# A change to a kernel

A Trainium2 kernel in Tile for eight cores. Each change is traced through the code before it is run; then its result is given, and at the end why.

## The inputs

From the reference program:

~~~python
kernel_name = 'mk_flamingo_gated_d1_seqx_r8_89dc6f'
~~~

The reference program's inputs, by name, type and shape, before any split over the cores:

~~~text
x: bfloat16 [8, 100, 256]
ctx_2048: bfloat16 [8, 1444, 256]
g_xattn: bfloat16 [1]
g_ffn: bfloat16 [1]
L0_xattn_Wq: bfloat16 [256, 2048]
L0_xattn_Wk: bfloat16 [256, 2048]
L0_xattn_Wv: bfloat16 [256, 2048]
L0_xattn_Wo: bfloat16 [2048, 256]
L0_ffn_gate_w: bfloat16 [64, 256]
L0_ffn_w_gate: bfloat16 [64, 176, 256]
L0_ffn_w_up: bfloat16 [64, 176, 256]
L0_ffn_w_down: bfloat16 [64, 256, 176]
L0_ffn_sh_gate: bfloat16 [352, 256]
L0_ffn_sh_up: bfloat16 [352, 256]
L0_ffn_sh_down: bfloat16 [256, 352]
~~~

## The kernel

This version passes the check below.

~~~python
import math
import concourse.bass as bass
import concourse.tile as tile
from concourse import mybir
from concourse.masks import make_identity
F32 = mybir.dt.float32
BF16 = mybir.dt.bfloat16
ACT = mybir.ActivationFunctionType
ALU = mybir.AluOpType
AX = mybir.AxisListType
CORES = ("core_a", "core_b", "hbm")
S, D, NK, H, HD = 100, 256, 1444, 16, 128
E, F, EL, FS = 64, 176, 8, 352
CAP = 150
KT = 12
KLAST = NK - 11 * 128
GH = 4
GN = GH * S
FT = EL * F // 128
HI = 1e18
LN_HI = math.log(HI)
SPLIT = ((0, 64), (64, 36))
def input_shard_spec():
    return {
        "x": (CORES, None, None),
        "ctx_2048": (CORES, None, None),
        "L0_ffn_w_gate": (CORES, None, None),
        "L0_ffn_w_up": (CORES, None, None),
        "L0_ffn_w_down": (CORES, None, None),
    }
def kernel(tc, ins, outs):
    nc = tc.nc
    out = outs[0]
    with (
        tc.sbuf_pool(name="big", bufs=1) as big,
        tc.sbuf_pool(name="work", bufs=2) as work,
        tc.psum_pool(name="ps_s", bufs=4) as ps_s,
        tc.psum_pool(name="ps_o", bufs=1) as ps_o,
        tc.psum_pool(name="ps_m", bufs=2) as ps_m,
    ):
        x_sb = big.tile([S, D], BF16, name="x_sb")
        ctx = big.tile([128, KT, D], BF16, name="ctx")
        ctx_d = ins["ctx_2048"][0]
        wq = [big.tile([128, 2, 512], BF16, name=f"wq{g}") for g in range(4)]
        wk0 = big.tile([128, 2, 512], BF16, name="wk0")
        wkT = [big.tile([128, GH, D], BF16, name=f"wkT{i}") for i in range(4)]
        wv = big.tile([128, 2, H * HD], BF16, name="wv")
        wo = big.tile([128, H, D], BF16, name="wo")
        wq_d = ins["L0_xattn_Wq"][:, :].rearrange("(k p) n -> p k n", p=128)
        wk_d = ins["L0_xattn_Wk"][:, :].rearrange("(k p) n -> p k n", p=128)
        wv_d = ins["L0_xattn_Wv"][:, :].rearrange("(k p) n -> p k n", p=128)
        wo_d = ins["L0_xattn_Wo"][:, :].rearrange("(h p) n -> p h n", p=128)
        def cols(g):
            return slice(g * 512, (g + 1) * 512)
        def ctx_load(eng, a, b):
            eng.dma_start(ctx[:, a:b, :], ctx_d[a * 128 : b * 128, :].rearrange("(k p) d -> p k d", p=128))
        ones = big.tile([128, 512], BF16, name="ones")
        nc.vector.memset(ones[:, 0:128], 1.0)
        nc.vector.memset(ones[:, 128:512], 1.0)
        nc.vector.memset(ctx[32:64, 11, :], 0.0)
        nc.vector.memset(ctx[64:128, 11, :], 0.0)
        nc.sync.dma_start(x_sb[:], ins["x"][0])
        nc.scalar.dma_start(wk0[:], wk_d[:, :, cols(0)])
        nc.sync.dma_start(wq[0][:], wq_d[:, :, cols(0)])
        ctx_load(nc.scalar, 0, 4)
        nc.scalar.preload_act_table_set("natural_log_exp_and_others")
        ctx_load(nc.sync, 4, 8)
        ctx_load(nc.sync, 8, 11)
        nc.sync.dma_start(ctx[0:KLAST, 11, :], ctx_d[11 * 128 : NK, :])
        for g in range(1, 4):
            nc.sync.dma_start_transpose(wkT[g][:], ins["L0_xattn_Wk"][:, cols(g)])
            nc.sync.dma_start(wq[g][:], wq_d[:, :, cols(g)])
            if g == 1:
                gsc = big.tile([128, 2], BF16, name="gsc")
                nc.sync.dma_start(gsc[:, 0:1], ins["g_xattn"][:].unsqueeze(0).to_broadcast([128, 1]))
                nc.sync.dma_start(gsc[:, 1:2], ins["g_ffn"][:].unsqueeze(0).to_broadcast([128, 1]))
                nc.sync.dma_start(wv[:, :, 0:1024], wv_d[:, :, 0:1024])
                nc.sync.dma_start(wo[:, 0:8, :], wo_d[:, 0:8, :])
        nc.sync.dma_start(wv[:, :, 1024:2048], wv_d[:, :, 1024:2048])
        nc.sync.dma_start(wo[:, 8:16, :], wo_d[:, 8:16, :])
        wgT = big.tile([128, 2, EL * F], BF16, name="wgT")
        wuT = big.tile([128, 2, EL * F], BF16, name="wuT")
        wd = big.tile([128, 2, EL * F], BF16, name="wd")
        shgT = big.tile([128, 2, FS], BF16, name="shgT")
        shuT = big.tile([128, 2, FS], BF16, name="shuT")
        shd = big.tile([128, 2, FS], BF16, name="shd")
        gwb = big.tile([128, 2, E], BF16, name="gwb")
        for m in range(2):
            nc.sync.dma_start(
                wd[:, m, :].rearrange("p (e f) -> p e f", e=EL),
                ins["L0_ffn_w_down"][:, m * 128 : (m + 1) * 128, :].rearrange("e p f -> p e f"),
            )
        nc.sync.dma_start(shd[:], ins["L0_ffn_sh_down"][:, :].rearrange("(k p) f -> p k f", p=128))
        nc.sync.dma_start_transpose(gwb[:], ins["L0_ffn_gate_w"][:, :])
        for t, nm in ((wgT, "L0_ffn_w_gate"), (wuT, "L0_ffn_w_up")):
            nc.sync.dma_start_transpose(t[:], ins[nm][:, :, :].rearrange("e f d -> (e f) d"))
        for t, nm in ((shgT, "L0_ffn_sh_gate"), (shuT, "L0_ffn_sh_up")):
            nc.sync.dma_start_transpose(t[:], ins[nm][:, :])
        eps = big.tile([S, 1], F32, name="eps")
        nc.gpsimd.memset(eps[:], 1e-5)
        mhalf = big.tile([S, 1], F32, name="mhalf")
        nc.gpsimd.memset(mhalf[:], -0.5)
        idf = big.tile([128, 128], F32, name="idf")
        idb = big.tile([128, 128], BF16, name="idb")
        make_identity(nc, idb[:])
        nc.gpsimd.tensor_copy(idf[:], idb[:])
        onef = big.tile([128, 1], F32, name="onef")
        nc.vector.memset(onef[:], 1.0)
        pre = big.tile([1, 1], F32, name="pre")
        ctxT = big.tile([128, 2, KT * 128], BF16, name="ctxT")
        qkT = big.tile([128, 2, H * S], BF16, name="qkT")
        wdT = big.tile([128, FT, D], BF16, name="wdT")
        shdT = big.tile([128, 3, D], BF16, name="shdT")
        gwT = big.tile([128, 2, E], F32, name="gwT")
        xT_k = [big.tile([128, 8, SPLIT[0][1]], BF16, name=f"xT_k{k}") for k in range(2)]
        xT_1 = big.tile([128, 8, 2, SPLIT[1][1]], BF16, name="xT_1")
        w_all = big.tile([E, 2 * S], BF16, name="w_all")
        y_all = [big.tile([128, 8, 2 * n], BF16, name=f"y_all{i}") for i, (_, n) in enumerate(SPLIT)]
        fin_all = big.tile([S, 8, D], BF16, name="fin_all")
        xT_own = big.tile([128, 2, S], BF16, name="xT_own")
        wT_own = big.tile([E, 2 * S], BF16, name="wT_own")
        y_own = [big.tile([128, 8, 2 * n], BF16, name=f"y_own{i}") for i, (_, n) in enumerate(SPLIT)]
        fin_own = big.tile([S, D], BF16, name="fin_own")
        x1 = big.tile([S, D], F32, name="x1")
        cnt = big.tile([1, 4], F32, name="cnt")
        wba = [big.tile([128, 8 * n], BF16, name=f"wba{i}") for i, (_, n) in enumerate(SPLIT)]
        pbuf = [big.tile([128, KT, GN], BF16, name=f"pbuf{i}") for i in range(2)]
        def norm_scale(src, t0=0, n=S):
            st = work.tile([S, 6], F32, name="bnst")
            mv = work.tile([S, 2], F32, name="bnmv")
            rs = work.tile([S, 1], F32, name="bnrs")
            ts_ = slice(t0, t0 + n)
            nc.vector.bn_stats(st[ts_, :], src[ts_, :])
            nc.vector.bn_aggr(mv[ts_, :], st[ts_, :])
            nc.scalar.activation(rs[ts_, :], mv[ts_, 1:2], ACT.Ln, bias=eps[ts_, :])
            nc.scalar.activation(rs[ts_, :], rs[ts_, :], ACT.Exp, scale=-0.5)
            return mv, rs
        def norm_scale_slow(src, t0, n):
            st = work.tile([S, 6], F32, name="bnst")
            mv = work.tile([S, 2], F32, name="bnmv")
            rs = work.tile([S, 1], F32, name="bnrs")
            ts_ = slice(t0, t0 + n)
            nc.vector.bn_stats(st[ts_, :], src[ts_, :])
            nc.vector.bn_aggr(mv[ts_, :], st[ts_, :])
            nc.vector.tensor_scalar(rs[ts_, :], mv[ts_, 1:2], 1e-5, None, ALU.add)
            nc.gpsimd.tensor_tensor(rs[ts_, :], rs[ts_, :], mhalf[ts_, :], ALU.pow)
            return mv, rs
        def norm_apply(src, dst, sc, t0=0, n=S, step=D):
            mv, rs = sc
            ts_ = slice(t0, t0 + n)
            for a in range(0, D, step):
                nc.vector.tensor_scalar(
                    dst[ts_, a : a + step], src[ts_, a : a + step], mv[ts_, 0:1], rs[ts_, :], ALU.subtract, ALU.mult
                )
        def mtile(shape, dt, name):
            return ps_m.tile(shape, dt, name=name, tag="m")
        def otile(i):
            return lambda shape, dt, name: ps_o.tile(shape, dt, name=name, tag=f"ot{i}")
        def stile(shape, dt, name):
            return ps_s.tile(shape, dt, name=name, tag="s")
        cc_cm = tc.collective(
            replica_groups=[list(range(8))],
            shared_outs=[xT_k[0][:], xT_k[1][:], xT_1[:], w_all[:], y_all[0][:], y_all[1][:], fin_all[:]],
            sems=8,
        )
        cpv, cps = nc.vector.tensor_copy, nc.scalar.copy
        ORDER = {mybir.EngineType.PE, mybir.EngineType.Activation, mybir.EngineType.DVE}
        with cc_cm as cc:
            xn = big.tile([S, D], BF16, name="xn")
            norm_apply(x_sb, xn, norm_scale(x_sb))
            for p in pbuf:
                nc.gpsimd.memset(p[32:64, 11, :], 0.0)
                nc.gpsimd.memset(p[64:128, 11, :], 0.0)
            emat = big.tile([E, 8, 128], BF16, name="emat")
            nc.gpsimd.memset(emat[:], 1.0)
            nc.gpsimd.affine_select(
                out=emat[:], in_=emat[:], pattern=[[128, 8], [1, 128]], compare_op=ALU.is_ge, fill=0.0, base=0,
                channel_multiplier=-16,
            )
            nc.gpsimd.affine_select(
                out=emat[:], in_=emat[:], pattern=[[-128, 8], [-1, 128]], compare_op=ALU.is_ge, fill=0.0, base=15,
                channel_multiplier=16,
            )
            before = big.tile([E, E], BF16, name="before")
            nc.gpsimd.memset(before[:], 0.0)
            for r in range(1, 8):
                nc.gpsimd.tensor_add(before[:, 8 * r : E], before[:, 8 * r : E], idb[0:E, 0 : E - 8 * r])
            tri = big.tile([S, S], BF16, name="tri")
            nc.gpsimd.memset(tri[:], 1.0)
            nc.gpsimd.affine_select(
                out=tri[:], in_=tri[:], pattern=[[1, S]], compare_op=ALU.is_ge, fill=0.0, base=0,
                channel_multiplier=-1,
            )
            tg = big.tile([128, 2], F32, name="tg")
            xnT = big.tile([128, 2, S], BF16, name="xnT")
            qT = [None] * 4
            def tanh_g():
                e = big.tile([128, 2], F32, name="tge")
                d = big.tile([128, 2], F32, name="tgd")
                nc.vector.tensor_scalar(e[:], gsc[:], -2.0, None, ALU.mult)
                nc.vector.scalar_tensor_tensor(e[:], gsc[:], 2.0, e[:], ALU.mult, ALU.min)
                nc.scalar.activation(e[:], e[:], ACT.Exp)
                nc.vector.tensor_scalar(d[:], e[:], 1.0, None, ALU.add)
                nc.vector.reciprocal(d[:], d[:])
                nc.vector.tensor_scalar(e[:], e[:], -1.0, 1.0, ALU.mult, ALU.add)
                nc.vector.tensor_mul(d[:], d[:], e[:])
                nc.vector.tensor_scalar(e[:], gsc[:], 0.0, None, ALU.is_ge)
                nc.vector.tensor_scalar(e[:], e[:], 2.0, -1.0, ALU.mult, ALU.add)
                nc.vector.tensor_mul(tg[:], d[:], e[:])
            def warm(n):
                pt = stile([128, 512], F32, "pwarm")
                for i in range(n):
                    nc.tensor.matmul(pt[:, 0:128], ones[:, 0:128], ones[:, 0:128], start=True, stop=True)
            def xn_tr():
                pt = stile([128, 2, 128], BF16, "ptx")
                for k in range(2):
                    nc.tensor.transpose(pt[:, k, 0:S], xn[:, k * 128 : (k + 1) * 128], idb[0:S, 0:S])
                cpv(xnT[:], pt[:, :, 0:S])
            def prep_w(g, cp=cpv, mid=None):
                step = 2 if g == 0 else GH
                for j0 in range(0, GH, step):
                    pw = (stile if g == 0 else mtile)([128, 8, 128], BF16, "pw")
                    for j in range(j0, j0 + step):
                        for k in range(2):
                            nc.tensor.transpose(pw[:, j * 2 + k, :], wk0[:, k, j * HD : (j + 1) * HD], idb[:])
                    cp(
                        wkT[g][:, j0 : j0 + step, :],
                        pw[:, 2 * j0 : 2 * (j0 + step), :].rearrange("p (j k) d -> p j (k d)", k=2),
                    )
                    if mid and j0 == 0:
                        mid()
            def prep_q(g):
                qT[g] = work.tile([128, GN], BF16, name="qT")
                step = 2 if g == 0 else GH
                for j0 in range(0, GH, step):
                    pq = (stile if g == 0 else mtile)([128, GN], F32, "pq")
                    for j in range(j0, j0 + step):
                        for k in range(2):
                            nc.tensor.matmul(
                                pq[:, j * S : (j + 1) * S], wq[g][:, k, j * HD : (j + 1) * HD], xnT[:, k, :],
                                start=(k == 0), stop=(k == 1),
                            )
                    c = slice(j0 * S, (j0 + step) * S)
                    (cpv if j0 == 0 else cps)(qT[g][:, c], pq[:, c])
            def prep_k(g, k, cp=cpv):
                pk = mtile([128, GN], F32, "pk")
                for j in range(GH):
                    w = wkT[g][:, j, :]
                    nc.tensor.matmul(
                        pk[:, j * S : (j + 1) * S], w[:, k * 128 : (k + 1) * 128],
                        qT[g][:, j * S : (j + 1) * S], start=True, stop=True,
                    )
                cp(qkT[:, k, g * GN : (g + 1) * GN], pk[:])
            def ctx_tr(k0, n, cp):
                pt = stile([128, 2, n * 128], BF16, "ptc")
                for j in range(n):
                    for k in range(2):
                        nc.tensor.transpose(
                            pt[:, k, j * 128 : (j + 1) * 128], ctx[:, k0 + j, k * 128 : (k + 1) * 128], idb[:]
                        )
                cp(ctxT[:, :, k0 * 128 : (k0 + n) * 128], pt[:])
            def score(g, kt):
                sc = stile([128, 512], F32, "sc")
                r = 128 if kt < 11 else KLAST
                for k in range(2):
                    nc.tensor.matmul(
                        sc[:, 0:GN], ctxT[:, k, kt * 128 : (kt + 1) * 128],
                        qkT[:, k, g * GN : (g + 1) * GN], start=(k == 0), stop=(k == 1),
                    )
                return nc.scalar.activation(pbuf[g % 2][0:r, kt, :], sc[0:r, 0:GN], ACT.Exp, scale=HD**-0.5)
            ots = {}
            def pv(g, kt):
                if kt == 0:
                    ots[g] = [ps_o.tile([128, 512], F32, name=f"ot{m}") for m in range(2)]
                for m in range(2):
                    nc.tensor.matmul(
                        ots[g][m][:, 0:GN], ctx[:, kt, m * 128 : (m + 1) * 128], pbuf[g % 2][:, kt, :],
                        start=(kt == 0), stop=(kt == KT - 1),
                    )
            s6s, rls, lnls, oTs, uTs = {}, {}, {}, {}, {}
            def den_sum(g):
                p = pbuf[g % 2]
                s6 = work.tile([128, 6, GN], BF16, name="s6", bufs=1)
                nc.vector.tensor_add(s6[:], p[:, 0:6, :], p[:, 6:12, :])
                nc.vector.tensor_add(s6[:, 0:3, :], s6[:, 0:3, :], s6[:, 3:6, :])
                nc.vector.tensor_add(s6[:, 3, :], s6[:, 0, :], s6[:, 1, :])
                nc.vector.tensor_add(s6[:, 4, :], s6[:, 2, :], s6[:, 3, :])
                s6s[g] = s6
            def den_early(g, i):
                p = pbuf[g % 2]
                add = nc.vector.tensor_add
                if i == 2:
                    s6 = s6s[g] = work.tile([128, 4, GN], BF16, name="s6e", bufs=1)
                    add(s6[:, 0:3, :], p[:, 0:3, :], p[:, 3:6, :])
                s6 = s6s[g]
                if i == 3:
                    add(s6[:, 0:2, :], s6[:, 0:2, :], p[:, 6:8, :])
                    add(s6[:, 0, :], s6[:, 0, :], s6[:, 1, :])
                if i == 4:
                    add(s6[:, 3, :], p[:, 8, :], p[:, 9, :])
                    add(s6[:, 2, :], s6[:, 2, :], s6[:, 3, :])
                    add(s6[:, 0, :], s6[:, 0, :], s6[:, 2, :])
                if i == 6:
                    add(s6[:, 3, :], p[:, 10, :], p[:, 11, :])
                    add(s6[:, 1, :], s6[:, 0, :], s6[:, 3, :])
            def den(g):
                pr = mtile([128, GN], F32, "pr")
                nc.tensor.matmul(pr[:], ones[:, 0:128], s6s[g][:, 4 if g < 3 else 1, :], start=True, stop=True)
                lnl = work.tile([128, GN], F32, name="lnl")
                nc.scalar.activation(lnl[:], pr[:], ACT.Ln)
                rls[g] = work.tile([128, GN], F32, name="rl")
                nc.scalar.activation(rls[g][:], lnl[:], ACT.Exp, scale=-1.0)
                lnls[g] = lnl
            def check(g):
                lnl = lnls[g]
                okt = work.tile([1, GN], BF16, name="okt", bufs=1)
                nc.vector.tensor_scalar(okt[:], rls[g][0:1, :], HI, None, ALU.is_le)
                nc.vector.scalar_tensor_tensor(
                    okt[:], lnl[0:1, :], LN_HI, okt[:], ALU.is_le, ALU.mult, accum_out=cnt[:, g : g + 1]
                )
            def evict_o(g):
                oTs[g] = [work.tile([128, GN], BF16, name=f"oT{m}") for m in range(2)]
                cpv(oTs[g][0][:], ots[g][0][:, 0:GN])
                cps(oTs[g][1][:], ots[g][1][:, 0:GN])
            def u_mm(g):
                uTs[g] = work.tile([128, GN], BF16, name="uT")
                pu = mtile([128, GN], F32, "pu")
                for j in range(GH):
                    h = g * GH + j
                    for m in range(2):
                        nc.tensor.matmul(
                            pu[:, j * S : (j + 1) * S], wv[:, m, h * HD : (h + 1) * HD],
                            oTs[g][m][:, j * S : (j + 1) * S], start=(m == 0), stop=(m == 1),
                        )
                nc.vector.tensor_mul(uTs[g][:], pu[:], rls[g][:])
            pxs = {}
            def px_mm(g):
                pxs[g] = mtile([S, D], F32, "px")
                for j in range(GH):
                    nc.tensor.matmul(
                        pxs[g][:], uTs[g][:, j * S : (j + 1) * S], wo[:, g * GH + j, :],
                        start=(j == 0), stop=(j == GH - 1),
                    )
            def px_add(g):
                nc.vector.scalar_tensor_tensor(
                    x1[:], pxs[g][:], tg[0:S, 0:1], x_sb[:] if g == 0 else x1[:], ALU.mult, ALU.add
                )
            def heads(ap):
                return ap.rearrange("p (j t) -> p j t", j=GH)
            def part(hf):
                t0, n = SPLIT[hf]
                return t0, n, slice(t0, t0 + n), slice(0, GH * n)
            def pv_p(hf, kt):
                t0, n, ts_, c = part(hf)
                if kt == 0:
                    if hf == 0:
                        ots[3, 0] = [ps_o.tile([128, 512], F32, name=f"ot{m}") for m in range(2)]
                    else:
                        ots[3, 1] = [stile([128, 512], F32, f"otp{m}") for m in range(2)]
                for m in range(2):
                    nc.tensor.matmul(
                        heads(ots[3, hf][m][:, c]), ctx[:, kt, m * 128 : (m + 1) * 128],
                        heads(pbuf[1][:, kt, :])[:, :, ts_], start=(kt == 0), stop=(kt == KT - 1),
                    )
            def evict_p(hf):
                t0, n, ts_, c = part(hf)
                oTs[3, hf] = [work.tile([128, GN], BF16, name=f"oT{m}") for m in range(2)]
                cpv(oTs[3, hf][0][:, c], ots[3, hf][0][:, c])
                cps(oTs[3, hf][1][:, c], ots[3, hf][1][:, c])
            def u_p(hf):
                t0, n, ts_, c = part(hf)
                uTs[3, hf] = work.tile([128, GN], BF16, name="uT")
                pu = mtile([128, GN], F32, "pu")
                for j in range(GH):
                    h = 3 * GH + j
                    for m in range(2):
                        nc.tensor.matmul(
                            pu[:, j * n : (j + 1) * n], wv[:, m, h * HD : (h + 1) * HD],
                            oTs[3, hf][m][:, j * n : (j + 1) * n], start=(m == 0), stop=(m == 1),
                        )
                nc.vector.tensor_mul(heads(uTs[3, hf][:, c]), heads(pu[:, c]), heads(rls[3][:])[:, :, ts_])
            def px_p(hf):
                t0, n, ts_, c = part(hf)
                pxs[3, hf] = stile([S, D], F32, "pxp")
                for j in range(GH):
                    nc.tensor.matmul(
                        pxs[3, hf][ts_, :], uTs[3, hf][:, j * n : (j + 1) * n], wo[:, 3 * GH + j, :],
                        start=(j == 0), stop=(j == GH - 1),
                    )
            def px_add_p(hf):
                t0, n, ts_, c = part(hf)
                nc.vector.scalar_tensor_tensor(
                    x1[ts_, :], pxs[3, hf][ts_, :], tg[ts_, 0:1], x1[ts_, :], ALU.mult, ALU.add
                )
            def tr_d(t0, cp, mk=stile):
                n = min(4, FT - t0)
                pt = mk([128, 4, 2, 128], BF16, "ptd")
                for j in range(n):
                    for k in range(2):
                        nc.tensor.transpose(
                            pt[:, j, k, :], wd[:, k, :].rearrange("p (c t) -> p c t", t=FT)[:, :, t0 + j], idb[:]
                        )
                def ev(cp):
                    cp(wdT[:, t0 : t0 + n, :], pt[:, 0:n, :, :].rearrange("p j k d -> p j (k d)"))
                if cp is None:
                    return ev
                ev(cp)
            def tr_shd():
                pt = mtile([128, 3, 256], BF16, "pts2")
                for j in range(3):
                    r = 128 if j < 2 else 96
                    for k in range(2):
                        nc.tensor.transpose(
                            pt[0:r, j, k * 128 : (k + 1) * 128], shd[:, k, j * 128 : j * 128 + r], idb[:]
                        )
                def ev(cp):
                    cp(shdT[:, 0:2, :], pt[:, 0:2, :])
                    cp(shdT[0:96, 2, :], pt[0:96, 2, :])
                return ev
            with tc.manual_schedule(engines=ORDER):
                warm(26)
                prep_w(0, cps, xn_tr)
                prep_q(0)
                ctx_tr(0, 2, cpv)
                prep_k(0, 0, cps)
                prep_k(0, 1)
                ctx_tr(2, 2, cps)
                ctx_tr(4, 4, cpv)
                for kt in range(4):
                    score(0, kt)
                score(0, 4)
                score(0, 5)
                ctx_tr(8, 4, cpv)
                prep_q(1)
                score(0, 6)
                score(0, 7)
                prep_k(1, 0)
                score(0, 8)
                score(0, 9)
                prep_k(1, 1)
                score(0, 10)
                score(0, 11)
                tanh_g()
                for g in range(3):
                    for i in range(6):
                        score(g + 1, 2 * i)
                        score(g + 1, 2 * i + 1)
                        if i == 0 and g > 0:
                            u_mm(g - 1)
                        pv(g, 2 * i)
                        pv(g, 2 * i + 1)
                        if i == 0:
                            den_sum(g)
                        if g == 2 and 2 <= i <= 4:
                            den_early(3, i)
                        if i == 1 and g > 0:
                            px_mm(g - 1)
                            px_add(g - 1)
                        if i == 2 and g < 2:
                            prep_q(g + 2)
                        if i == 3 and g < 2:
                            prep_k(g + 2, 0)
                        if i == 4 and g < 2:
                            prep_k(g + 2, 1)
                        if i == 3:
                            den(g)
                            if g < 2:
                                check(g)
                    evict_o(g)
                tr_d(0, cps)
                den_early(3, 6)
                check(2)
                for kt in range(3):
                    pv_p(0, kt)
                den(3)
                lc = mtile([S, 16], F32, "lc")
                for j in range(GH):
                    nc.tensor.matmul(
                        lc[:, j : j + 1], s6s[3][:, 1, j * S : (j + 1) * S], ones[:, 0:1], start=True, stop=True
                    )
                ok = work.tile([S, 6], F32, name="ok", bufs=1)
                nc.vector.tensor_scalar(ok[:, 0:GH], lc[:, 0:GH], 1.0 / HI, None, ALU.is_ge)
                nc.vector.scalar_tensor_tensor(
                    ok[:, 0:GH], lc[:, 0:GH], HI, ok[:, 0:GH], ALU.is_le, ALU.mult, accum_out=ok[:, 5:6]
                )
                nc.scalar.mul(gwT[:], gwb[:], 0.5)
                for kt in range(3, 6):
                    pv_p(0, kt)
                u_mm(2)
                pf = mtile([1, 4], F32, "pf")
                nc.tensor.matmul(pf[:, 0:1], ok[:, 5:6], onef[0:S, :], start=True, stop=True)
                nc.vector.tensor_copy(cnt[:, 3:4], pf[:, 0:1])
                tot = work.tile([1, 1], F32, name="tot")
                nc.vector.reduce_sum(tot[:], cnt[:], axis=AX.X)
                flag = work.tile([1, 1], mybir.dt.int32, name="flag")
                nc.vector.tensor_scalar(flag[:], tot[:], -1.0, float(S * H), ALU.mult, ALU.add)
                for kt in range(6, KT):
                    pv_p(0, kt)
                evict_p(0)
                for kt in range(3):
                    pv_p(1, kt)
                fv = nc.values_load(flag[:], min_val=0, max_val=S * H)
                u_p(0)
                px_mm(2)
                px_add(2)
                px_p(0)
                with tc.If(fv > 0):
                    cpv(x1[:], x_sb[:])
                    with tc.For_i(0, H, 1) as h:
                        srow = work.tile([S, 3, 482], F32, name="srow", bufs=1)
                        prow = work.tile([S, NK], BF16, name="prow", bufs=1)
                        mx = work.tile([S, 4], F32, name="mx")
                        for c in range(3):
                            w = 482 if c < 2 else NK - 964
                            sc = ps_o.tile([128, 512], F32, name="scx", tag="ot0")
                            for k in range(2):
                                nc.tensor.matmul(
                                    sc[0:S, 0:w], qkT[:, k, bass.ds(h * S, S)],
                                    ctxT[:, k, c * 482 : c * 482 + w], start=(k == 0), stop=(k == 1),
                                )
                            cpv(srow[:, c, 0:w], sc[0:S, 0:w])
                        sflat = srow[:].rearrange("p c n -> p (c n)")[:, 0:NK]
                        nc.vector.reduce_max(mx[:, 0:1], sflat, axis=AX.X)
                        nc.vector.tensor_scalar(mx[:, 1:2], mx[:, 0:1], -(HD**-0.5), None, ALU.mult)
                        nc.scalar.activation(
                            prow[:], sflat, ACT.Exp, scale=HD**-0.5, bias=mx[:, 1:2], accum_out=mx[:, 2:3]
                        )
                        nc.vector.reciprocal(mx[:, 3:4], mx[:, 2:3])
                        px_ = pbuf[0]
                        for k0 in range(0, KT, 6):
                            pt = ps_o.tile([128, 8, 128], BF16, name="ptp", tag="ot1")
                            for kt in range(k0, k0 + 6):
                                r = 128 if kt < 11 else KLAST
                                nc.tensor.transpose(
                                    pt[0:r, kt - k0, 0:S], prow[:, kt * 128 : kt * 128 + r], idb[0:S, 0:S]
                                )
                            n = 6 if k0 == 0 else 5
                            cpv(px_[:, k0 : k0 + n, 0:S], pt[:, 0:n, 0:S])
                            if n == 5:
                                cpv(px_[0:KLAST, 11, 0:S], pt[0:KLAST, 5, 0:S])
                        oT = work.tile([128, 2, S], BF16, name="oTx", bufs=1)
                        for m in range(2):
                            po = mtile([128, S], F32, "pox")
                            for kt in range(KT):
                                r = 128 if kt < 11 else KLAST
                                nc.tensor.matmul(
                                    po[:], ctx[0:r, kt, m * 128 : (m + 1) * 128], px_[0:r, kt, 0:S],
                                    start=(kt == 0), stop=(kt == KT - 1),
                                )
                            cpv(oT[:, m, :], po[:])
                        pu = mtile([128, S], F32, "pux")
                        for m in range(2):
                            nc.tensor.matmul(
                                pu[:], wv[:, m, bass.ds(h * HD, HD)], oT[:, m, :], start=(m == 0), stop=(m == 1)
                            )
                        uT = work.tile([128, S], BF16, name="uTx", bufs=1)
                        cpv(uT[:], pu[:])
                        px = mtile([S, D], F32, "pxz")
                        nc.tensor.matmul(px[:], uT[:], wo[:, bass.ds(h, 1), :], start=True, stop=True)
                        dx = work.tile([S, D], F32, name="dxx", bufs=1)
                        nc.vector.tensor_scalar(dx[:], px[:], mx[:, 3:4], tg[0:S, 0:1], ALU.mult, ALU.mult)
                        nc.vector.tensor_add(x1[:], x1[:], dx[:])
                    nc.vector.memset(pxs[3, 0][:], 0.0)
                    for m in range(2):
                        nc.vector.memset(ots[3, 1][m][:], 0.0)
                    nc.vector.memset(pbuf[1][:], 0.0)
                    nc.vector.memset(rls[3][:], 0.0)
                xn2 = big.tile([S, D], F32, name="xn2")
                xnf = big.tile([128, 2, S], F32, name="xnf")
                px_add_p(0)
                for kt in range(3, KT):
                    pv_p(1, kt)
                sc0 = norm_scale(x1, *SPLIT[0])
                evict_p(1)
                nc.scalar.activation(pre[:], onef[0:1, :], ACT.Silu)
                norm_apply(x1, xn2, sc0, *SPLIT[0], 128)
                tr_d(4, cps, otile(0))
                u_p(1)
                pt = [stile([128, 128], F32, f"ptx{k}") for k in range(2)]
                n = SPLIT[0][1]
                for k in range(2):
                    nc.tensor.transpose(pt[k][:, 0:n], xn2[0:n, k * 128 : (k + 1) * 128], idf[0:n, 0:n])
                    cpv(xT_own[:, k, 0:n], pt[k][:, 0:n])
                    cc.remote_dma_broadcast_einops(
                        xT_k[k][:], xT_own[:, k, 0:n], remote_sem=cc.sems[7 if k == 0 else 0],
                        repeat="R p t -> S p R t",
                    )
                ev_wd8 = tr_d(8, None, otile(1))
                px_p(1)
                px_add_p(1)
                sc1 = norm_scale_slow(x1, *SPLIT[1])
                ev_shd = tr_shd()
                def second_tokens():
                    pt = [otile(k)([128, 128], F32, f"pty{k}") for k in range(2)]
                    n = SPLIT[1][0]
                    for k in range(2):
                        nc.tensor.transpose(pt[k][:, 0:S], xn2[:, k * 128 : (k + 1) * 128], idf[0:S, 0:S])
                    for k in range(2):
                        cps(xnf[:, k, :], pt[k][:, 0:S])
                        cpv(xT_own[:, k, n:S], pt[k][:, n:S])
                    cc.remote_dma_broadcast_einops(
                        xT_1[:], xT_own[:, :, n:S], remote_sem=cc.sems[6], repeat="R p k t -> S p R k t"
                    )
                msk = big.tile([S, E], BF16, name="msk")
                wgt = big.tile([S, E], F32, name="wgt")
                plg = mtile([S, E], F32, "plg")
                def logits():
                    for k in range(2):
                        nc.tensor.matmul(plg[:], xnf[:, k, :], gwT[:, k, :], start=(k == 0), stop=(k == 1))
                def route():
                    lg = big.tile([S, E], F32, name="lg")
                    cpv(lg[:], plg[:])
                    top = big.tile([S, 8], F32, name="top")
                    ex = big.tile([S, E], F32, name="ex")
                    zs = big.tile([S, 1], F32, name="zs")
                    th = big.tile([S, E], F32, name="th")
                    nc.vector.max(top[:], lg[:])
                    nc.scalar.activation(th[:], lg[:], ACT.Tanh, bias=top[:, 0:1], scale=-1.0)
                    yield
                    rest = big.tile([S, E], F32, name="rest")
                    nc.vector.memset(top[:, 6:8], 3.0e38)
                    nc.vector.match_replace(rest[:], top[:], lg[:], -3.0e38)
                    nc.vector.tensor_scalar(ex[:], th[:], 1.0, None, ALU.add)
                    nc.vector.tensor_tensor(msk[:], rest[:], lg[:], ALU.not_equal)
                    nc.vector.reciprocal(ex[:], ex[:])
                    nc.vector.scalar_tensor_tensor(
                        ex[:], th[:], 1.0, ex[:], ALU.subtract, ALU.mult, accum_out=zs[:]
                    )
                    em = big.tile([S, E], F32, name="em")
                    ts = big.tile([S, 1], F32, name="ts")
                    nc.vector.scalar_tensor_tensor(em[:], ex[:], 1.0, msk[:], ALU.mult, ALU.mult, accum_out=ts[:])
                    yield
                    den = big.tile([S, 1], F32, name="den")
                    nc.vector.scalar_tensor_tensor(den[:], zs[:], 1e-20, ts[:], ALU.mult, ALU.add)
                    rden = big.tile([S, 1], F32, name="rden")
                    nc.vector.reciprocal(rden[:], den[:])
                    nc.vector.tensor_scalar(wgt[:], em[:], rden[:], tg[0:S, 1:2], ALU.mult, ALU.mult)
                    yield
                def route_send():
                    pwt = mtile([E, 256], F32, "pwt")
                    nc.tensor.transpose(pwt[:, 0:S], wgt[:], idf[0:S, 0:S])
                    nc.tensor.matmul(pwt[:, 128 : 128 + S], msk[:], tri[:], start=True, stop=True)
                    cpv(
                        wT_own[:].rearrange("e (i t) -> e i t", i=2),
                        pwt[:].rearrange("e (i t) -> e i t", i=2)[:, :, 0:S],
                    )
                    cc.remote_dma_broadcast_einops(
                        w_all[:], wT_own[:], remote_sem=cc.sems[1], rearrange="R (S e) t -> S (R e) t"
                    )
                hsh = big.tile([128, 3, S], BF16, name="hsh")
                psh = []
                def pgu(j):
                    o = 0 if j < 2 else 2
                    return psh[j // 2][:, (j - o) * 2 * S : (j - o + 1) * 2 * S].rearrange("p (i t) -> p i t", i=2)
                def shared_mm(j):
                    if not psh:
                        psh.extend(ps_o.tile([128, 512], F32, name=f"psh{i}", tag=f"ot{i}") for i in range(2))
                    r = 128 if j < 2 else 96
                    for i, wt in enumerate((shgT, shuT)):
                        for k in range(2):
                            nc.tensor.matmul(
                                pgu(j)[0:r, i, :], wt[:, k, j * 128 : j * 128 + r], xT_own[:, k, :],
                                start=(k == 0), stop=(k == 1),
                            )
                def shared_ev(j):
                    r = 128 if j < 2 else 96
                    sg = work.tile([128, S], BF16, name="sgs")
                    nc.scalar.activation(sg[0:r, :], pgu(j)[0:r, 0, :], ACT.Silu)
                    nc.vector.tensor_mul(hsh[0:r, j, :], pgu(j)[0:r, 1, :], sg[0:r, :])
                z = big.tile([S, D], F32, name="z")
                def shared_down():
                    pz = mtile([S, D], F32, "pz")
                    for j in range(3):
                        r = 128 if j < 2 else 96
                        nc.tensor.matmul(pz[:], hsh[0:r, j, :], shdT[0:r, j, :], start=(j == 0), stop=(j == 2))
                    nc.vector.scalar_tensor_tensor(z[:], pz[:], tg[0:S, 1:2], x1[:], ALU.mult, ALU.add)
                cc.wait_inc(cc.sems[7], 16, acquire=[xT_k[0][:]])
                cc.wait_inc(cc.sems[0], 16, acquire=[xT_k[1][:]])
                thr = big.tile([E, 1], F32, name="thr")
                wkeep = big.tile([E, S], BF16, name="wkeep")
                def xv(hf, k):
                    return xT_k[k][:] if hf == 0 else xT_1[:, :, k, :]
                def v(ap):
                    return ap.rearrange("p (r t) -> p r t", r=8)
                h0a = [big.tile([128, FT, 8 * SPLIT[0][1]], BF16, name="h0a")]
                h1s, yps = {}, {}
                gu, banks = {}, []
                def gate_up_mm(hf, ft, mid=None):
                    t0, n = SPLIT[hf]
                    N = 8 * n
                    if not banks:
                        banks.extend(stile([128, 512], F32, f"gu{i}") for i in range(4))
                    pg_, pu_ = banks[ft % 2], banks[2 + ft % 2]
                    pair = ((pg_, wgT), (pu_, wuT)) if hf == 0 else ((pu_, wuT), (pg_, wgT))
                    order = [(d, k) for d in pair for k in range(2)]
                    if hf == 0 and ft == 0:
                        order.sort(key=lambda dk: dk[1])
                    for i, ((dst, wt), k) in enumerate(order):
                        if i == 2 and mid:
                            mid()
                        nc.tensor.matmul(
                            v(dst[:, 0:N]), wt[:, k, :].rearrange("p (c t) -> p c t", t=FT)[:, :, ft], xv(hf, k),
                            start=(k == 0), stop=(k == 1),
                        )
                    gu[hf, ft] = (pg_, pu_)
                def gate_up_ev(hf, ft):
                    N = 8 * SPLIT[hf][1]
                    pg_, pu_ = gu.pop((hf, ft))
                    sg = work.tile([128, 512], BF16, name="sg", bufs=3)
                    if hf == 1:
                        uw = work.tile([128, 512], BF16, name="uw")
                        nc.vector.tensor_mul(uw[:, 0:N], pu_[:, 0:N], wba[hf][:])
                        nc.scalar.activation(sg[:, 0:N], pg_[:, 0:N], ACT.Silu)
                        h1s[hf, ft] = work.tile([128, 512], BF16, name="h1", bufs=6)
                        nc.vector.tensor_mul(h1s[hf, ft][:, 0:N], uw[:, 0:N], sg[:, 0:N])
                        return
                    nc.scalar.activation(sg[:, 0:N], pg_[:, 0:N], ACT.Silu)
                    up = pu_
                    if 4 <= ft <= 7:
                        up = work.tile([128, 512], BF16, name="uw")
                        nc.scalar.copy(up[:, 0:N], pu_[:, 0:N])
                    return lambda: nc.vector.tensor_mul(h0a[hf][:, ft, :], up[:, 0:N], sg[:, 0:N])
                def weights():
                    cc.wait_inc(cc.sems[1], 16, acquire=[w_all[:]])
                    pc = mtile([E, 4], F32, "pc")
                    nc.tensor.matmul(pc[:, 0:1], before[:], w_all[:, 2 * S - 1 : 2 * S], start=True, stop=True)
                    nc.vector.tensor_scalar(thr[:], pc[:, 0:1], -1.0, float(CAP), ALU.mult, ALU.add)
                    nc.vector.scalar_tensor_tensor(
                        wkeep[:], w_all[:, S : 2 * S], thr[:], w_all[:, 0:S], ALU.is_le, ALU.mult
                    )
                def weights_spread(hf):
                    t0, n = SPLIT[hf]
                    pb = mtile([128, 512], F32, "pb")
                    for r in range(8):
                        nc.tensor.matmul(
                            pb[:, r * n : (r + 1) * n], emat[:, r, :], wkeep[:, t0 : t0 + n], start=True, stop=True
                        )
                    cps(wba[hf][:], pb[:, 0 : 8 * n])
                def weigh(hf, ft):
                    N = 8 * SPLIT[hf][1]
                    h1s[hf, ft] = work.tile([128, 512], BF16, name="h1", bufs=6)
                    nc.vector.tensor_mul(h1s[hf, ft][:, 0:N], h0a[hf][:, ft, :], wba[hf][:])
                def down(hf, ft):
                    N = 8 * SPLIT[hf][1]
                    if ft == 0:
                        yps[hf] = [ps_o.tile([128, 512], F32, name=f"yps{m}", tag=f"ot{m}") for m in range(2)]
                    for m in range(2):
                        nc.tensor.matmul(
                            yps[hf][m][:, 0:N], wdT[:, ft, m * 128 : (m + 1) * 128], h1s[hf, ft][:, 0:N],
                            start=(ft == 0), stop=(ft == FT - 1),
                        )
                def y_send(hf):
                    N = 8 * SPLIT[hf][1]
                    yo = y_own[hf][:].rearrange("p r (m t) -> p r m t", m=2)
                    cpv(yo[:, :, 0, :], v(yps[hf][0][:, 0:N]))
                    cps(yo[:, :, 1, :], v(yps[hf][1][:, 0:N]))
                    cc.remote_dma_broadcast_einops(
                        y_all[hf][:], y_own[hf][:], remote_sem=cc.sems[2 + hf], rearrange="R p S f -> S p R f"
                    )
                def sum_y(hf):
                    n = SPLIT[hf][1]
                    cc.wait_inc(cc.sems[2 + hf], 16, acquire=[y_all[hf][:]])
                    t4 = big.tile([128, 4, 2 * n], F32, name="t4")
                    nc.gpsimd.tensor_tensor(t4[:], y_all[hf][:, 0:4, :], y_all[hf][:, 4:8, :], ALU.add)
                    nc.gpsimd.tensor_tensor(t4[:, 0:2, :], t4[:, 0:2, :], t4[:, 2:4, :], ALU.add)
                    nc.gpsimd.tensor_tensor(t4[:, 0, :], t4[:, 0, :], t4[:, 1, :], ALU.add)
                    return t4
                def acc_y(hf, t4=None):
                    t0, n = SPLIT[hf]
                    ts_ = slice(t0, t0 + n)
                    ms = [slice(m * 128, (m + 1) * 128) for m in range(2)]
                    acc = [mtile([S, 128], F32, f"acc{m}") for m in range(2)]
                    if t4 is not None:
                        for m in range(2):
                            nc.tensor.transpose(acc[m][ts_, :], t4[:, 0, m * n : (m + 1) * n], idf[:])
                            nc.vector.tensor_add(fin_own[ts_, ms[m]], acc[m][ts_, :], z[ts_, ms[m]])
                    else:
                        for m in range(2):
                            nc.tensor.matmul(acc[m][ts_, :], idf[0:S, ts_], z[:, ms[m]], start=True, stop=False)
                        cc.wait_inc(cc.sems[2 + hf], 16, acquire=[y_all[hf][:]])
                        y3 = big.tile([128, 3, 2 * n], BF16, name="y3")
                        nc.vector.tensor_add(y3[:], y_all[hf][:, 2:5, :], y_all[hf][:, 5:8, :])
                        for src, k in ((y_all[hf], 2), (y3, 3)):
                            for m in range(2):
                                for r in range(k):
                                    nc.tensor.matmul(
                                        acc[m][ts_, :], src[:, r, m * n : (m + 1) * n], idb[:],
                                        start=False, stop=(k == 3 and r == 2),
                                    )
                        cpv(fin_own[ts_, ms[0]], acc[0][ts_, :])
                        cps(fin_own[ts_, ms[1]], acc[1][ts_, :])
                    cc.remote_dma_broadcast_einops(
                        fin_all[t0 : t0 + n, :, :], fin_own[t0 : t0 + n, :], remote_sem=cc.sems[4 + hf],
                        repeat="R p f -> S p R f",
                    )
                    cc.wait_inc(cc.sems[4 + hf], 16, acquire=[fin_all[t0 : t0 + n, :, :]])
                    nc.sync.dma_start(
                        out[:, t0 : t0 + n, :].rearrange("r p f -> p r f"), fin_all[t0 : t0 + n, :, :]
                    )
                steps = route()
                mids = {3: logits}
                for ft in range(FT):
                    gate_up_mm(0, ft, mids.get(ft))
                    if ft == 6:
                        shared_mm(0)
                        shared_mm(1)
                        route_send()
                        shared_mm(2)
                    mul = gate_up_ev(0, ft)
                    if ft == 8:
                        weights()
                    if ft == 9:
                        weights_spread(0)
                    if ft == 0:
                        ev_wd8(cps)
                        mul()
                        norm_apply(x1, xn2, sc1, *SPLIT[1], 128)
                        continue
                    if ft == 2:
                        second_tokens()
                    if 3 <= ft <= 5:
                        next(steps)
                    if ft == 4:
                        ev_shd(cps)
                        cc.wait_inc(cc.sems[6], 16, acquire=[xT_1[:]])
                    if ft < 10:
                        mul()
                    if 7 <= ft <= 8:
                        shared_ev(ft - 7)
                    if ft == 8:
                        shared_ev(2)
                for ft in range(4):
                    weigh(0, ft)
                mul()
                for ft in range(FT):
                    if ft + 4 < FT:
                        weigh(0, ft + 4)
                    down(0, ft)
                    if ft == 3:
                        shared_down()
                    if ft == 6:
                        weights_spread(1)
                y_send(0)
                t4 = sum_y(0)
                for ft in range(FT + 3):
                    if ft < FT:
                        gate_up_mm(1, ft)
                        gate_up_ev(1, ft)
                    if ft >= 3:
                        down(1, ft - 3)
                    if ft == 7:
                        acc_y(0, t4)
                y_send(1)
                acc_y(1)
~~~

## The check

Each version is built for the chip and then run in the instruction-level simulator with its race detector on. The run must end, and the outputs must be finite and agree with the reference within bounds. A version can fail by a data race, a semaphore race, a deadlock, NaN or inf, wrong values, a read of memory that it has not written, or a refusal by the build. The simulator fills memory that was never written with NaN and refuses most reads of bytes that still belong to an earlier tile. Tile gives a tile its slot at its first write; tiles of one tag take their slots in the order in which the code first writes them, while other ready work may be reordered; a deadlock over slots is found when the kernel is built.

## Change 1, to the kernel above

~~~diff
--- before.py
+++ after.py
@@ -83,19 +83,20 @@
         wd = big.tile([128, 2, EL * F], BF16, name="wd")
         shgT = big.tile([128, 2, FS], BF16, name="shgT")
         shuT = big.tile([128, 2, FS], BF16, name="shuT")
-        shd = big.tile([128, 2, FS], BF16, name="shd")
+        shdT = big.tile([128, 3, D], BF16, name="shdT")
         gwb = big.tile([128, 2, E], BF16, name="gwb")
         for m in range(2):
             nc.sync.dma_start(
                 wd[:, m, :].rearrange("p (e f) -> p e f", e=EL),
                 ins["L0_ffn_w_down"][:, m * 128 : (m + 1) * 128, :].rearrange("e p f -> p e f"),
             )
-        nc.sync.dma_start(shd[:], ins["L0_ffn_sh_down"][:, :].rearrange("(k p) f -> p k f", p=128))
         nc.sync.dma_start_transpose(gwb[:], ins["L0_ffn_gate_w"][:, :])
         for t, nm in ((wgT, "L0_ffn_w_gate"), (wuT, "L0_ffn_w_up")):
             nc.sync.dma_start_transpose(t[:], ins[nm][:, :, :].rearrange("e f d -> (e f) d"))
         for t, nm in ((shgT, "L0_ffn_sh_gate"), (shuT, "L0_ffn_sh_up")):
             nc.sync.dma_start_transpose(t[:], ins[nm][:, :])
+        nc.sync.dma_start_transpose(shdT[:, 0:2, :], ins["L0_ffn_sh_down"][:, 0:256])
+        nc.sync.dma_start_transpose(shdT[0:96, 2, :], ins["L0_ffn_sh_down"][:, 256:FS])
         eps = big.tile([S, 1], F32, name="eps")
         nc.gpsimd.memset(eps[:], 1e-5)
         mhalf = big.tile([S, 1], F32, name="mhalf")
@@ -110,7 +111,6 @@
         ctxT = big.tile([128, 2, KT * 128], BF16, name="ctxT")
         qkT = big.tile([128, 2, H * S], BF16, name="qkT")
         wdT = big.tile([128, FT, D], BF16, name="wdT")
-        shdT = big.tile([128, 3, D], BF16, name="shdT")
         gwT = big.tile([128, 2, E], F32, name="gwT")
         xT_k = [big.tile([128, 8, SPLIT[0][1]], BF16, name=f"xT_k{k}") for k in range(2)]
         xT_1 = big.tile([128, 8, 2, SPLIT[1][1]], BF16, name="xT_1")
@@ -392,10 +392,13 @@
                 nc.vector.scalar_tensor_tensor(
                     x1[ts_, :], pxs[3, hf][ts_, :], tg[ts_, 0:1], x1[ts_, :], ALU.mult, ALU.add
                 )
-            def tr_d(t0, cp, mk=stile):
+            ptds = {}
+            def tr_d(t0, cp, mk=stile, part=range(4)):
                 n = min(4, FT - t0)
-                pt = mk([128, 4, 2, 128], BF16, "ptd")
-                for j in range(n):
+                if part[0] == 0:
+                    ptds[t0] = mk([128, 4, 2, 128], BF16, "ptd")
+                pt = ptds[t0]
+                for j in range(part[0], min(n, part[-1] + 1)):
                     for k in range(2):
                         nc.tensor.transpose(
                             pt[:, j, k, :], wd[:, k, :].rearrange("p (c t) -> p c t", t=FT)[:, :, t0 + j], idb[:]
@@ -405,18 +408,6 @@
                 if cp is None:
                     return ev
                 ev(cp)
-            def tr_shd():
-                pt = mtile([128, 3, 256], BF16, "pts2")
-                for j in range(3):
-                    r = 128 if j < 2 else 96
-                    for k in range(2):
-                        nc.tensor.transpose(
-                            pt[0:r, j, k * 128 : (k + 1) * 128], shd[:, k, j * 128 : j * 128 + r], idb[:]
-                        )
-                def ev(cp):
-                    cp(shdT[:, 0:2, :], pt[:, 0:2, :])
-                    cp(shdT[0:96, 2, :], pt[0:96, 2, :])
-                return ev
             with tc.manual_schedule(engines=ORDER):
                 warm(26)
                 prep_w(0, cps, xn_tr)
@@ -503,7 +494,9 @@
                 u_p(0)
                 px_mm(2)
                 px_add(2)
+                tr_d(4, None, otile(0), range(0, 2))
                 px_p(0)
+                ev_wd4 = tr_d(4, None, otile(0), range(2, 4))
                 with tc.If(fv > 0):
                     cpv(x1[:], x_sb[:])
                     with tc.For_i(0, H, 1) as h:
@@ -574,7 +567,8 @@
                 evict_p(1)
                 nc.scalar.activation(pre[:], onef[0:1, :], ACT.Silu)
                 norm_apply(x1, xn2, sc0, *SPLIT[0], 128)
-                tr_d(4, cps, otile(0))
+                ev_wd4(cps)
+                ev_wd8 = tr_d(8, None, otile(1))
                 u_p(1)
                 pt = [stile([128, 128], F32, f"ptx{k}") for k in range(2)]
                 n = SPLIT[0][1]
@@ -585,11 +579,9 @@
                         xT_k[k][:], xT_own[:, k, 0:n], remote_sem=cc.sems[7 if k == 0 else 0],
                         repeat="R p t -> S p R t",
                     )
-                ev_wd8 = tr_d(8, None, otile(1))
                 px_p(1)
                 px_add_p(1)
                 sc1 = norm_scale_slow(x1, *SPLIT[1])
-                ev_shd = tr_shd()
                 def second_tokens():
                     pt = [otile(k)([128, 128], F32, f"pty{k}") for k in range(2)]
                     n = SPLIT[1][0]
@@ -821,7 +813,6 @@
                     if 3 <= ft <= 5:
                         next(steps)
                     if ft == 4:
-                        ev_shd(cps)
                         cc.wait_inc(cc.sems[6], 16, acquire=[xT_1[:]])
                     if ft < 10:
                         mul()
~~~

### Trace

1. The diff, hunk by hunk.
   - Load section: `shd` goes, and `shdT` is declared there instead. The plain load of `L0_ffn_sh_down` goes. Two `dma_start_transpose` on the sync queue now write `shdT[:, 0:2, :]` and `shdT[0:96, 2, :]`.
   - The later declaration of `shdT` goes.
   - `tr_d` gains `part` and a dictionary `ptds`, so one PSUM tile can be filled by two calls.
   - `tr_shd` goes, along with its tag-`m` tile `pts2`.
   - Before `tc.If(fv > 0)`: `tr_d(4, None, otile(0), range(0, 2))`, then `ev_wd4 = tr_d(4, None, otile(0), range(2, 4))`. This is tag `ot0`.
   - After the If: `tr_d(4, cps, otile(0))` becomes `ev_wd4(cps)`, and `tr_d(8, None, otile(1))` moves up in front of `u_p(1)`.
   - The old place of `tr_d(8, ...)`, the call `ev_shd = tr_shd()` and `ev_shd(cps)` go.

2. New transposes: shapes. `shared_down` multiplies `hsh` by `shdT[0:r, j, :]`, so `shdT[p, j, d]` must hold `sh_down[d, j*128 + p]`. The first DMA reads [256, 256] into [128, 2, 256], the form that `wkT[g]` already takes from a [256, 512] slice. The second reads [256, 96] into [96, 256], with r = 96 for j = 2. Rows 96 to 127 of chunk 2 stay unwritten, and the only reader takes `shdT[0:r, ...]`. The contents and names fit.

3. New transposes: legality. The dtype is 2 bytes, the destination is SBUF, the partition counts 128 and 96 are multiples of 16, and the issuer is the sync queue. The Trainium skill's DMA page asks for these. Is the second source, 96 columns wide, too narrow for an xbar tile? That page says an input with a free dim under 128 can fall back to a rearranged access pattern, which is slow but works. If one descriptor moves each element, the count is 256 * 96 = 24,576, or 1,536 per engine over 16 engines, far under 65,535. All transposing DMAs here come from one queue. A small doubt remains about the builder accepting this narrow form, since the printed lines do not show how it handles it.

4. `tr_d` with `part`. FT = 8 * 176 / 128 = 11. For t0 = 0, n = 4 and the default runs j = 0..3. For t0 = 8, n = 3 and j stops at min(3, 4) = 3. For t0 = 4, the first call allocates and writes j = 0, 1; the second finds `part[0]` = 2, takes `ptds[4]` and writes j = 2, 3. The parameter named `part` shadows the helper `part(hf)` only inside `tr_d`, which does not call it. Eight transposes of 128 bf16 columns make 2048 bytes, one bank. All four j are present before `ev` copies `pt[:, 0:4]`. This closes.

5. Getting slot `ot0` before the If. `ps_o` has `bufs=1`, so `ot0` is one bank. Its previous holder is `ots[3, 0][0]`, with matmuls kt = 0..11 and last read `cpv(oTs[3, hf][0][:, c], ots[3, hf][0][:, c])` in `evict_p(0)`. That call stands before `u_p(0)`, `px_mm(2)` and the new `tr_d`, so the slot is released by DVE work earlier in the order. The first write of `ptds[4]` obtains it without trouble.

6. What happens to `ot0` inside the If? The body opens, for each h and c, with
   `sc = ps_o.tile([128, 512], F32, name="scx", tag="ot0")`
   and a matmul into `sc[0:S, 0:w]`. For h = 0, c = 0 this is the next first write in tag `ot0` after `ptds[4]`. With one slot, it requires `ptds[4]` to be released. That release depends on every accessor, and the last one is `cp(wdT[:, t0 : t0 + n, :], ...)` run by `ev_wd4(cps)`.

7. Where is that accessor? After the If come `px_add_p(0)`, `pv_p(1, 3..11)`, `norm_scale`, `evict_p(1)`, the Silu activation, `norm_apply`, and only then `ev_wd4(cps)`. Can the scheduler pull the copy forward? `manual_schedule(engines=ORDER)` names PE, Activation and DVE, so ScalarE keeps the written order. An If is also scheduled as a discrete unit whose contents do not mix with outside instructions. The copy therefore cannot precede the body's matmul.

8. The cycle: the `scx` matmul waits for bank `ot0`; the bank waits for the ScalarE copy; the copy stands behind the If, which holds the matmul. Does it matter that the fallback may never be taken, fv being 0 on good inputs? The slot is assigned when the body is scheduled, at build, whatever the runtime value of `flag`. A deadlock over slots is found at build.

9. Did the earlier kernel have a tile held across the If that shows such holding is safe? `pxs[3, 0]` and the two `otp` tiles are held across it, but they belong to tag `s` with four slots, and the body writes no tag-`s` tile. `pxs[2]` in tag `m` is read by `px_add(2)` in front of the If, so `pox`, `pux` and `pxz` find slots. The body uses only `ot0`, `ot1` and `m`, and none of these was held across the If before. The change breaks just that for `ot0`. `ot1` is unaffected: `tr_d(8, ...)` still follows the If.

10. Remaining places. `ev_wd8(cps)` runs at ft = 0 and `second_tokens` takes `ot0` and `ot1` at ft = 2, so both would be free after their copies. Removing `tr_shd` releases an `m` slot early. The sync DMA into `shdT` is followed by a tracked read in `shared_down` far later. SBUF shrinks by `shd`, 2 * 352 * 2 = 1408 bytes.

11. Weighing. The `ot0` cycle is certain on every schedule and is met at build, before any simulation. A refusal of the 96-column transpose would come earlier but is only a small possibility. A silent overwrite of `ptds[4]` by `scx` is not the expected form, since slots wait for release. The forecast is a slot deadlock between the held `ptd` tile and `scx`.

Verdict before the run: it deadlocks (chance of passing: 4 in 100).

### Result

The version deadlocked.

~~~text
concourse.bass_interp.DeadlockException: Deadlock detected!
Tile scx_927 (needed by I-910, BassTileConditionalBlock from kernel.py::500) is waiting for a slot of tag 'ot0' of pool 'ps_o' (bufs=1); all of that tag's slots are held by ptd_896.
If the tiles on a line above must be live at the same time, raise bufs= for their tag or give some of them another tag.
Core 0, ins I-1006, InstTensorScalarPtr from kernel.py::392 deadlocked waiting for instruction I-998, InstTensorTensor from kernel.py::555 to complete in instruction I-1006
Core 0, ins I-1006, InstTensorScalarPtr from kernel.py::392 deadlocked waiting for instruction I-999, InstMemset from kernel.py::556 to complete in instruction I-1006
Core 0, ins I-1006, InstTensorScalarPtr from kernel.py::392 deadlocked waiting for instruction I-911, InstTensorCopy from kernel.py::501 to complete in instruction I-1006
Core 0, ins I-1006, InstTensorScalarPtr from kernel.py::392 deadlocked waiting for instruction I-910, BassTileConditionalBlock from kernel.py::500 to start in instruction I-1006
Core 0, ins I-1007, InstMatmult from kernel.py::361 deadlocked waiting for instruction I-1002, InstMemset from kernel.py::559 to complete in instruction I-1007
Core 0, ins I-1007, InstMatmult from kernel.py::361 deadlocked waiting for instruction I-1000, InstMemset from kernel.py::558 to complete in instruction I-1007
Core 0, ins I-1007, InstMatmult from kernel.py::361 deadlocked waiting for instruction I-910, BassTileConditionalBlock from kernel.py::500 to start in instruction I-1007
Core 0, ins I-1008, InstMatmult from kernel.py::361 deadlocked waiting for instruction I-1002, InstMemset from kernel.py::559 to complete in instruction I-1008
Core 0, ins I-1008, InstMatmult from kernel.py::361 deadlocked waiting for instruction I-1001, InstMemset from kernel.py::558 to complete in instruction I-1008
Core 0, ins I-1008, InstMatmult from kernel.py::361
~~~

## Trying a fix

Steps 6 to 8 found this: `scx_927`, needed by block I-910, wants the one `ot0` slot that `ptd_896` holds until `ev_wd4(cps)`. The tile needs a tag that the If body never takes: `s` has four slots, three held there by `otp0`, `otp1` and `pxp`.

~~~diff
--- before.py
+++ after.py
@@ -495,7 +495,7 @@
                 px_mm(2)
                 px_add(2)
-                tr_d(4, None, otile(0), range(0, 2))
+                tr_d(4, None, stile, range(0, 2))
                 px_p(0)
-                ev_wd4 = tr_d(4, None, otile(0), range(2, 4))
+                ev_wd4 = tr_d(4, None, stile, range(2, 4))
                 with tc.If(fv > 0):
                     cpv(x1[:], x_sb[:])
~~~

With `ptd` in tag `s`, the If body finds `ot0`, `ot1` and `m` free. Four tiles then fill all four `s` slots across the If. The next `s` tiles, `ptx0` and `ptx1`, are written after `px_add_p(0)`, `evict_p(1)` and `ev_wd4(cps)`, so every slot has been released. No bank is added. What remains is the new load of `shdT`, above all the 96-column transpose, whose data the deadlock kept from being tested; a pass is expected. Chance of passing: 88 in 100.

The patched version passed the check.

The run confirms that the slot cycle is gone and that the outputs agree with the 96-column transpose kept; the patched version was not run on a chip. The patch cures the fault for the check without raising any `bufs=` and keeps the whole change, with `ev_wd4(cps)` still after the If. It gives up the spare slot: all four `s` slots are held across the If. The two `shdT` transposes were not tested alone.

## Why change 1 failed

A Tile If is scheduled as one unit, so no slot that its body needs may depend on an instruction that is ordered after the If. Here `manual_schedule(engines=ORDER)` keeps the ScalarE copy of `ev_wd4(cps)` behind the If, and that copy alone would release the one `ot0` slot. That comes from Tile's scheduling and slot rules together with the code. Before the change, the tile of `tr_d(4, cps, otile(0))` had both its first write and its last read behind the If, after the body's own uses of tag `ot0`.

On a chip. The build stops while the instructions are being ordered, so no program exists and nothing reaches a chip.

The trace in hindsight. The forecast was right. Steps 6 to 8 decided it and hold.

One step is false in part. Step 9 says that "the body writes no tag-`s` tile". Near its end the body has `nc.vector.memset(pxs[3, 0][:], 0.0)` and `nc.vector.memset(ots[3, 1][m][:], 0.0)`, which write tag-`s` tiles. Those tiles already hold their slots and the body allocates no new tile of tag `s`, so the conclusion of step 9 stands, and the repair rests on it.

Step 3's doubt about the 96-column transpose is settled for the check by the patched version, which keeps it.

To carry over. When a tile's first write is moved ahead of a Tile If but its last use stays ordered behind it, check whether the If's body allocates from the same tag and whether that tag has a slot to spare.
